# A change to a kernel

A Trainium2 kernel in Tile for eight cores. Each change is traced through the code before it is run; then its result is given, and at the end why.

## The inputs

From the reference program:

~~~python
kernel_name = 'mk_sandwich_d1_jaxref_r4_b998a3'
~~~

The reference program's inputs, by name, type and shape, before any split over the cores:

~~~text
L0_attn_x: bfloat16 [2, 2048, 256]
L0_attn_in_proj_W: bfloat16 [2048, 256]
L0_attn_in_proj_b: bfloat16 [2048]
L0_attn_conv_w: bfloat16 [512, 4]
L0_attn_conv_b: bfloat16 [512]
L0_attn_dyn_W: bfloat16 [96, 512]
L0_attn_dyn_b: bfloat16 [96]
L0_attn_dt_c: bfloat16 [32]
L0_attn_selB_W: bfloat16 [64, 512]
L0_attn_selC_W: bfloat16 [64, 512]
L0_attn_seldt_W: bfloat16 [32, 512]
L0_attn_beta_W: bfloat16 [32, 512]
L0_attn_beta_b: bfloat16 [32]
L0_attn_rg_W: bfloat16 [32, 512]
L0_attn_rg_b: bfloat16 [32]
L0_attn_ug_W: bfloat16 [32, 512]
L0_attn_ug_b: bfloat16 [32]
L0_attn_Q_W: bfloat16 [1024, 512]
L0_attn_out_W: bfloat16 [256, 512]
L0_attn_D: bfloat16 [512]
L0_attn_rms_w: bfloat16 [256]
L0_attn_gn_w: bfloat16 [512]
L0_attn_gn_b: bfloat16 [512]
L0_ffn_Wr: bfloat16 [256, 8]
L0_ffn_W1: bfloat16 [8, 256, 1024]
L0_ffn_b1: bfloat16 [8, 1024]
L0_ffn_W2: bfloat16 [8, 1024, 256]
L0_ffn_b2: bfloat16 [8, 256]
~~~

## The kernel

This version passes the check below. Parts that the changes do not touch are left out, as marked.

~~~python
import numpy as np
import concourse.bass as bass
import concourse.tile as tile
from concourse import mybir
F32 = mybir.dt.float32
BF = mybir.dt.bfloat16
U32 = mybir.dt.uint32
AF = mybir.ActivationFunctionType
OP = mybir.AluOpType
AX = mybir.AxisListType
P = 128
H = 32
GROUPS = [list(range(8))]
def input_shard_spec():
    return {}
def _bitrev7(i):
    return int(format(i, "07b")[::-1], 2)
def _tables():
    ident = np.eye(P, dtype=np.float32)
    perm = np.zeros((P, P), np.float32)
    for i in range(P):
        perm[i, _bitrev7(i)] = 1.0
# ... lines 23 to 27 left out
    import ml_dtypes
    constb = np.concatenate([ident, perm, -ident], axis=1).astype(ml_dtypes.bfloat16)
    h = np.arange(H, dtype=np.float32)
    rope = (np.float32(1.0) / np.power(np.float32(10000.0), h / np.float32(H))).astype(np.float32)
    per = np.zeros((8, P, 240), np.float32)
    for core in range(8):
        q, b = core % 4, core // 4
        t = (q * 512 + np.arange(512, dtype=np.float32)).reshape(P, 4)
        per[core, :, :128] = (t[:, :, None] * rope[None, None, :]).reshape(P, 128)
        per[core, :, 128] = 0.0 if q == 0 else 1.0
        per[core, :, 129 + q] = 1.0
        for r in range(8):
            per[core, :, 133 + r] = 1.0 if r // 4 == b else 0.0
        for r in range(8):
            per[core, :, 144 + r] = 1.0 if r // 4 == b and r % 4 < q else 0.0
        for k in range(3):
            if k >= q:
                per[core, :, 152 + 24 * k:152 + 24 * k + 4] = 1.0
                per[core, :, 152 + 24 * k + 16:152 + 24 * k + 20] = 1.0
    return constb, gavg, per
def kernel(tc, ins, outs):
    nc = tc.nc
    V, S, T, G = nc.vector, nc.scalar, nc.tensor, nc.gpsimd
    out = outs[0]
    A = {k[len("L0_attn_"):]: v for k, v in ins.items() if k.startswith("L0_attn_")}
    Ff = {k[len("L0_ffn_"):]: v for k, v in ins.items() if k.startswith("L0_ffn_")}
    constb_np, const_np, per_np = _tables()
    constb_d = nc.inline_tensor(constb_np, name="constb")
    const_d = nc.inline_tensor(const_np, name="constt")
    per_d = nc.inline_tensor(per_np.reshape(8 * P, 240), name="pert")
    def tt(o, a, b, op, eng=V):
        return eng.tensor_tensor(o, a, b, op)
    def bc(ap, axis, n):
        ap = ap.unsqueeze(axis)
        shp = list(ap.shape)
        shp[axis] = n
        return ap.broadcast_to(shp)
    from contextlib import ExitStack
    with ExitStack() as st:
        one = st.enter_context(tc.sbuf_pool(name="one", bufs=1))
# ... lines 68 to 70 left out
        ps = [pst_.enter_context(tc.psum_pool(name="ps", bufs=8))]
        def sb(shape, dt, name, pool=one, tag=None):
            return pool.tile(shape, dt, name=name, tag=tag or name)
        def pst(shape, dt, name="psb"):
            return ps[0].tile(shape, dt, name=name, tag="psb")
        def mm(o, l, r, first, last):
            T.matmul(o, l, r, start=first, stop=last)
        constb = sb([P, 384], BF, "constb")
        nc.scalar.dma_start(out=constb[:], in_=constb_d[:, :])
        cwn = sb([P, 4, 4], BF, "cwn")
        nc.scalar.dma_start(out=cwn[:], in_=A["conv_w"][:, :].rearrange("(p t) j -> p t j", t=4))
        wnat = sb([P, 12, 256], BF, "wnat", tag="a8")
        wnz = sb([P, 4, 256], BF, "wnz", tag="zs")
        def wload(q, g):
            q.dma_start(out=wnz[:] if g == 0 else wnat[:, 4 * g - 4:4 * g, :],
                        in_=A["in_proj_W"][512 * g:512 * g + 512, :].rearrange("(n p) k -> p n k", p=P))
        wload(nc.scalar, 3)
        pid = nc.sync.partition_id()
        ecn = sb([P, 1], F32, "ecn")
        V.memset(ecn[:], float(np.e))
        ngc = sb([P, 1], F32, "ngc")
        V.memset(ngc[:], -1.0)
        eps = sb([P, 2], F32, "eps")
        V.memset(eps[:, 0:1], 1e-11)
        V.memset(eps[:, 1:2], 1e-5)
        warm = sb([1, 1], F32, "warm")
        S.activation(warm[:], eps[0:1, 1:2], AF.Abs_reciprocal_sqrt)
        xf = A["x"].flatten_outer_dims() if hasattr(A["x"], "flatten_outer_dims") else A["x"][:, :, :].flatten_outer_dims()
        xs = sb([P, 4, 256], BF, "xs")
        nc.sync.dma_start(out=xs[:], in_=xf[bass.ds(pid * 512, 512), :].rearrange("(c r) d -> c r d", r=4))
        xh = sb([4, 256], BF, "xh")
        hoff = (pid * 512 + 4092) % 4096
        nc.sync.dma_start(out=xh[:], in_=xf[bass.ds(hoff, 4), :])
        bz = A["in_proj_b"]
        rmsn = sb([2, P], BF, "rmsn")
        parn = sb([P, 6, 4], BF, "parn")
        bkr = sb([1, 1024], BF, "bkr")
        NS = 352
        brow = sb([1, NS], BF, "brow")
        V.memset(brow[:], 0.0)
        dtrow = sb([1, 32], BF, "dtrow")
        nc.gpsimd.dma_start(out=rmsn[:], in_=A["rms_w"][:].rearrange("(k p) -> k p", p=P))
        for n, src in [(5, bz[1536:2048]), (0, A["conv_b"][:])]:
            nc.gpsimd.dma_start(out=parn[:, n, :], in_=src.rearrange("(p t) -> p t", t=4))
        nc.gpsimd.dma_start(out=bkr[:], in_=bz[512:1536].unsqueeze(0))
        nc.gpsimd.dma_start(out=brow[0:1, 0:32], in_=A["dyn_b"][0:32].unsqueeze(0))
        nc.gpsimd.dma_start(out=brow[0:1, 64:96], in_=A["beta_b"][:].unsqueeze(0))
        nc.gpsimd.dma_start(out=brow[0:1, 96:128], in_=A["rg_b"][:].unsqueeze(0))
        nc.gpsimd.dma_start(out=brow[0:1, 128:160], in_=A["ug_b"][:].unsqueeze(0))
        nc.gpsimd.dma_start(out=brow[0:1, 160:224], in_=A["dyn_b"][32:96].unsqueeze(0))
        nc.gpsimd.dma_start(out=dtrow[:], in_=A["dt_c"][:].unsqueeze(0))
        for n, src in [(4, bz[0:512]), (1, A["D"][:]), (2, A["gn_w"][:]), (3, A["gn_b"][:])]:
            nc.gpsimd.dma_start(out=parn[:, n, :], in_=src.rearrange("(p t) -> p t", t=4))
        wload(nc.sync, 1)
        wload(nc.sync, 2)
        per = sb([P, 240], F32, "per")
        nc.sync.dma_start(out=per[:], in_=per_d[bass.ds(pid * P, P), :])
        snat = sb([P, 3, 512], BF, "snat", tag="e4")
        row = 0
        for w, lo, hi in [("dyn_W", 0, 32), ("seldt_W", 0, 32), ("beta_W", 0, 32), ("rg_W", 0, 32),
                          ("ug_W", 0, 32), ("dyn_W", 32, 96), ("selB_W", 0, 32), ("selB_W", 32, 64), ("selC_W", 0, 64)]:
            n, o = row // 128, row % 128
            nc.sync.dma_start(out=snat[o:o + hi - lo, n, :], in_=A[w][lo:hi, :])
            row += hi - lo
        wload(nc.sync, 0)
        qnat = sb([P, 8, 512], BF, "qnat", tag="b8")
        for g in range(2):
            nc.sync.dma_start(out=qnat[:, 4 * g:4 * g + 4, :],
                              in_=A["Q_W"][512 * g:512 * g + 512, :].rearrange("(n p) k -> p n k", p=P))
        onat = sb([P, 2, 512], BF, "onat", tag="g2")
        nc.sync.dma_start(out=onat[:], in_=A["out_W"][:, :].rearrange("(n p) k -> p n k", p=P))
        gavg_t = sb([P, 128], F32, "gavg")
        nc.sync.dma_start(out=gavg_t[:], in_=const_d[:, :])
        gavg = gavg_t[:]
        wr = sb([P, 2, 8], BF, "wr")
        nc.sync.dma_start(out=wr[:], in_=Ff["Wr"][:, :].rearrange("(k p) e -> p k e", p=P))
        b1n = sb([64, 128], BF, "b1n")
        nc.sync.dma_start(out=b1n[:], in_=Ff["b1"][:, :].rearrange("e (f p) -> (e f) p", p=P))
        ident = constb[:, 0:128]
        perm = constb[:, 128:256]
        nident = constb[:, 256:384]
        ones_r = sb([1, P], BF, "ones_r")
        V.memset(ones_r[:], 1.0)
        ones_c = sb([P, 1], BF, "ones_c")
        V.memset(ones_c[:], 1.0)
        par = sb([P, 6, 4], F32, "par")
        PIX = {"cb": 0, "D": 1, "gw": 2, "gb": 3, "bz": 4, "bv": 5}
        rmsp = sb([P, 2], F32, "rmsp")
        def pc(nm, k):
            return par[:, PIX[nm], k:k + 1]
        WT = sb([P, 2, 4, 512], BF, "WT", tag="WT8")
        def wgroup(g):
            src = wnz[:] if g == 0 else wnat[:, g - 4:g, :]
            res = []
            for kk in range(2):
                p1 = pst([P, 4, 128], BF)
                for n in range(4):
                    T.transpose(p1[:, n, :], src[:, n, kk * 128:(kk + 1) * 128], ident)
                res.append(p1)
            return g, res
        def wevac(gr, engs):
            g, res = gr
            for kk in range(2):
                p1 = res[kk]
                if g in (0, 12):
                    gi = 0 if g == 0 else 3
                    engs[kk](WT[:, kk, gi, :].rearrange("p (t q) -> p q t", t=4),
                             p1[:].rearrange("p n (q t) -> p (n q) t", t=4))
                else:
                    h0 = 16 if g == 8 else 0
                    for i in range(2):
                        engs[kk](WT[:, kk, 1 + i, :].rearrange("p (d h) -> p h d", h=H)[:, h0:h0 + 16, :],
                                 p1[:].rearrange("p n (h d i) -> p i (n h) d", h=4, i=2)[:, i, :, :])
        def keep(rhs, n):
            pw = pst([P, 512], F32)
            for _ in range(n):
                mm(pw[:, 0:rhs.shape[-1]], ident, rhs, True, True)
        keep(constb[:], 3)
        p1 = pst([P, 2], BF)
        T.transpose(p1[:], rmsn[:], ident[0:2, 0:2])
        S.copy(rmsp[:], p1[:])
        cw = sb([P, 4, 4], F32, "cw")
        V.tensor_copy(cw[:], cwn[:])
        diag = sb([P, 4, 4, P], BF, "diag", tag="d4")
        for t in range(4):
            for j in range(4):
                if j == 3 or (j == 2 and t % 2 == 1):
                    S.activation(diag[:, j, t, :], ident, AF.Copy, scale=cw[:, t, j:j + 1])
                else:
                    V.tensor_scalar(diag[:, j, t, :], ident, cw[:, t, j:j + 1], None, OP.mult)
        w12 = wgroup(12)
        wevac(w12, (S.copy, S.copy))
        keep(constb[:], 4)
        V.tensor_copy(par[:, 5], parn[:, 5])
        V.tensor_copy(par[:, 0], parn[:, 0])
        st6 = sb([P, 4, 6], F32, "st6")
        mv = sb([P, 4, 2], F32, "mv")
        mvh = sb([4, 2], F32, "mvh")
        st6h = sb([4, 6], F32, "st6h")
        rs8 = sb([P, 2, 4], F32, "rs8")
        rsh = sb([4, 1], F32, "rsh")
        xn = sb([P, 4, 256], BF, "xn", tag="h2")
        xnh = sb([4, 256], BF, "xnh")
        def xnorm(r):
            V.tensor_scalar(xn[:, r, :], xs[:, r, :], mv[:, r, 0:1], rs8[:, 0, r:r + 1], OP.subtract, OP.mult)
        for r in range(4):
            V.bn_stats(st6[:, r, :], xs[:, r, :])
            V.bn_aggr(mv[:, r, :], st6[:, r, :])
            S.activation(rs8[:, 0, r:r + 1], mv[:, r, 1:2], AF.Abs_reciprocal_sqrt, bias=eps[:, 0:1], scale=1.0 + 1e-6)
            if r >= 2:
                xnorm(r - 2)
        V.bn_stats(st6h[:], xh[:])
        xnorm(2)
        xnorm(3)
        V.bn_aggr(mvh[:], st6h[:])
        S.activation(rsh[:], mvh[:, 1:2], AF.Abs_reciprocal_sqrt, bias=eps[0:4, 0:1], scale=1.0 + 1e-6)
        V.tensor_scalar(xnh[:], xh[:], mvh[:, 0:1], rsh[:], OP.subtract, OP.mult)
        S.activation(rs8[:, 1, :], mv[:, :, 1], AF.Abs_reciprocal_sqrt, bias=eps[:, 1:2])
        w4 = wgroup(4)
        w8 = wgroup(8)
        xnT = sb([P, 2, 512], BF, "xnT")
        for kk in range(2):
            p1 = pst([P, 512], BF)
            for r in range(4):
                T.transpose(p1[:, r * 128:(r + 1) * 128], xn[:, r, kk * 128:(kk + 1) * 128], ident)
            if kk == 0:
                S.activation(xnT[:, kk, :], p1[:], AF.Copy, scale=rmsp[:, kk:kk + 1])
            else:
                V.tensor_scalar(xnT[:, kk, :], p1[:], rmsp[:, kk:kk + 1], None, OP.mult)
        xhT = sb([P, 2, 4], BF, "xhT")
        p1 = pst([P, 2, 4], BF)
        for kk in range(2):
            T.transpose(p1[:, kk, :], xnh[:, kk * 128:(kk + 1) * 128], ident[0:4, 0:4])
        for kk in range(2):
            V.tensor_scalar(xhT[:, kk, :], p1[:, kk, :], rmsp[:, kk:kk + 1], None, OP.mult)
        S.activation(warm[:], eps[0:1, 1:2], AF.Silu)
        Vp = sb([P, 4, 7, 130], BF, "Vp", tag="v4")
        p2 = pst([P, 4, 4], F32)
        for t in range(4):
            for kk in range(2):
                mm(p2[:, t, :], WT[:, kk, 3, t * 128:(t + 1) * 128], xhT[:, kk, :], kk == 0, kk == 1)
        for t in range(4):
            V.tensor_scalar(Vp[:, t, 3:7, 0], p2[:, t, :], pc("bv", t), per[:, 128:129], OP.add, OP.mult)
        uT = sb([P, 4, 512], BF, "uT")
        for t in range(4):
            p1 = pst([P, 512], F32)
            for kk in range(2):
                mm(p1[:], WT[:, kk, 3, t * 128:(t + 1) * 128], xnT[:, kk, :], kk == 0, kk == 1)
            pv = p1[:].rearrange("p (r c) -> p r c", r=4)
            if t % 2 == 0:
                S.activation(Vp[:, t, 3:7, 1:129], pv, AF.Identity, bias=pc("bv", t))
            else:
                V.tensor_scalar(Vp[:, t, 3:7, 1:129], pv, pc("bv", t), None, OP.add)
            V.tensor_copy(Vp[:, t, 0:3, 1:129], Vp[:, t, 4:7, 0:128])
        sT = sb([P, 4, NS], BF, "sT")
        def sgroup(n, rows):
            p1 = pst([P, 4, 128], BF)
            for t in range(4):
                T.transpose(p1[:, t, 0:rows], snat[0:rows, n, t:512:4], ident[0:rows, 0:rows])
            S.copy(sT[:, :, n * 128:n * 128 + rows], p1[:, :, 0:rows])
        def conv(t):
            p1 = pst([P, 4, 128], F32)
            for j in range(4):
                mm(p1[:], diag[:, j, t, :], Vp[:, t, j:j + 4, 1:129], j == 0, j == 3)
            S.activation(uT[:, t, :], p1[:].rearrange("p r c -> p (r c)"), AF.Silu, bias=pc("cb", t))
        conv(0)
        sgroup(0, 128)
        conv(1)
        sgroup(1, 128)
        sgroup(2, 96)
        wevac(w4, (V.tensor_copy, V.tensor_copy))
        wevac(w8, (V.tensor_copy, V.tensor_copy))
        w0 = wgroup(0)
        wevac(w0, (V.tensor_copy, V.tensor_copy))
        bkc = sb([1, 2, 512], BF, "bkc")
        for i in range(2):
            G.tensor_copy(bkc[:, i, :].rearrange("o (d h) -> o h d", h=H), bkr[:].rearrange("o (h d i) -> o i h d", h=H, i=2)[:, i])
        Kt = sb([P, 2, 4, 512], BF, "Kt", tag="a8")
        def kproj(r):
            for i in range(2):
                p1 = pst([P, 512], F32)
                mm(p1[:], ones_r[:], bkc[:, i, :], True, False)
                for kk in range(2):
                    mm(p1[:], xnT[:, kk, r * 128:(r + 1) * 128], WT[:, kk, 1 + i, :], False, kk == 1)
                S.copy(Kt[:, i, r, :], p1[:])
        pdt = pst([P, H], F32)
        mm(pdt[:], ones_r[:], dtrow[:], True, True)
        dtc = sb([P, H], F32, "dtc")
        pst_.close()
        pst_ = st.enter_context(ExitStack())
        php = pst_.enter_context(tc.psum_pool(name="php", bufs=1))
        ps[0] = pst_.enter_context(tc.psum_pool(name="ps1", bufs=4))
        hps = php.tile([P, 4, 512], F32, name="hps", tag="hps")
        for r in range(4):
            mm(hps[:, r, 0:NS], ones_r[:], brow[:], True, False)
        for t in range(4):
            if t < 2:
                conv(t + 2)
            for r in range(4):
                mm(hps[:, r, 0:NS], uT[:, t, r * 128:(r + 1) * 128], sT[:, t, :], False, t == 3)
        ao = sb([P, 2, 4, H], F32, "ao")
        sdt = sb([P, 4, H], F32, "sdt")
        gts = sb([P, 4, 96], F32, "gts")
        hp2 = sb([P, 4, 128], F32, "hp2", tag="hp")
        S.activation(dtc[:], pdt[:], AF.Softplus)
        S.activation(ao[:, 0], hps[:, :, 0:32], AF.Softplus)
        S.activation(sdt[:], hps[:, :, 32:64], AF.Softplus)
        S.copy(hp2[:], hps[:, :, 224:352])
        S.activation(gts[:], hps[:, :, 64:160], AF.Tanh, scale=0.5)
        for r in range(4):
            kproj(r)
        ut = sb([P, 4, 512], BF, "ut", tag="u4")
        for r in range(4):
            p1 = pst([P, 512], BF)
            for t in range(4):
                T.transpose(p1[:, t * 128:(t + 1) * 128], uT[:, t, r * 128:(r + 1) * 128], ident)
            S.copy(ut[:, r, :].rearrange("p (a t h) -> p h a t", t=4, h=H), p1[:].rearrange("p (t h a) -> p h a t", t=4, h=H))
        big = sb([P, 16384], BF, "big", tag="big")
        S5 = big[:, 0:6144].rearrange("p (s r c) -> p s r c", s=3, r=4)
        YY = big[:, 6144:12288].rearrange("p (q i j c) -> p q i j c", q=2, i=2, j=3)
        L128 = big[:, 12288:15360].rearrange("p (i j c) -> p i j c", i=2, j=3)
        sa1 = big[:, 15360:16384].rearrange("p (i c) -> p i c", i=2)
        def hs(name, tag=None):
            return sb([P, 4, H], F32, "h_" + name, tag="h_" + (tag or name))
        G.tensor_scalar(gts[:], gts[:], 0.5, 0.5, OP.mult, OP.add)
        alpha = ao[:, 0]
        beta, rg, ug = gts[:, :, 0:32], gts[:, :, 32:64], gts[:, :, 64:96]
# ... lines 338 to 340 left out
        om = hs("om")
        tt(om[:], hps[:, :, 160:192], per[:, 0:128].rearrange("p (r h) -> p r h", r=4), OP.add)
        tt(ao[:, 1], hps[:, :, 192:224], om[:], OP.add)
        den = hs("den")
        V.scalar_tensor_tensor(den[:], ao[:, 1], -1.0, ao[:, 1], OP.mult, OP.max)
        V.scalar_tensor_tensor(den[:], den[:], 1e-4, alpha, OP.add, OP.add)
        V.reciprocal(den[:], den[:])
        dt = hs("dt")
        tt(dt[:], den[:], bc(dtc[:], 1, 4), OP.mult)
        tt(dt[:], dt[:], sdt[:], OP.add)
        aw = sb([P, 2, 4, H], F32, "aw")
        V.scalar_tensor_tensor(aw[:], ao[:], 0.5, bc(dt[:], 1, 2), OP.mult, OP.mult)
        sq = sb([P, 2, 4, H], F32, "sq")
        tt(sq[:], aw[:], aw[:], OP.mult)
        qq = hs("qq")
        V.scalar_tensor_tensor(qq[:], sq[:, 0], 1.0, sq[:, 1], OP.add, OP.add)
        det = hs("det")
        V.scalar_tensor_tensor(det[:], aw[:, 0], 2.0, qq[:], OP.mult, OP.add)
        num = sb([P, 2, 4, H], F32, "num")
        lam = hs("lam")
# ... lines 361 to 367 left out
        tt(bst[:, :, 2], b1_[:], sB[:, :, 1, :], OP.mult, G)
        G.tensor_scalar(num[:, 1], aw[:, 1], 2.0, None, OP.mult)
        G.tensor_scalar(num[:, 0], qq[:], -1.0, 2.0, OP.mult, OP.add)
        V.reciprocal(det[:], det[:])
        G.tensor_scalar(lam[:], aw[:, 0], -1.0, 1.0, OP.mult, OP.add)
        tt(lam[:], lam[:], lam[:], OP.mult, G)
        tt(lam[:], lam[:], sq[:, 1], OP.add, G)
        G.tensor_scalar(lam[:], lam[:], 1e-19, None, OP.max)
        a12 = sb([P, 2, 4, H], F32, "a12")
        tt(a12[:], num[:], bc(det[:], 1, 2), OP.mult)
        for a in (1, 0):
            tt(gcf[:, :, 3 * a:3 * a + 3, :], bst[:], bc(a12[:, a], 2, 3), OP.mult)
        S.copy(gcf[:, :, 8:10, :], a12[:].rearrange("p a r h -> p r a h"))
        tt(lam[:], lam[:], det[:], OP.mult, G)
        lnl = hs("lnl", "qq")
        S.activation(lnl[:], lam[:], AF.Ln)
        vp = hs("vp", "b0")
        vq = hs("vq", "b1")
        gv = hs("gv", "lam")
        gb = hs("gb", "den")
        tt(gb[:], beta, ug, OP.mult, G)
        tt(vp[:], lnl[:], rg, OP.mult, G)
        S.activation(vp[:], vp[:], AF.Exp)
        G.tensor_scalar(vp[:], vp[:], -1.0, 1.0, OP.mult, OP.add)
        G.tensor_scalar(vp[:], vp[:], 1e-6, None, OP.max)
        S.activation(vq[:], vp[:], AF.Abs_reciprocal_sqrt)
        tt(gb[:], vp[:], gb[:], OP.mult, G)
        tt(gv[:], gb[:], vq[:], OP.mult, G)
        tt(gcf[:, :, 6, :], gv[:], sB[:, :, 0, :], OP.mult, G)
        tt(gcf[:, :, 7, :], gv[:], sB[:, :, 1, :], OP.mult, G)
        tt(S5[:, 1], Kt[:, 0], Kt[:, 1], OP.mult)
        tt(S5[:, 0], Kt[:, 0], Kt[:, 0], OP.mult)
        for r in range(4):
            S.activation(S5[:, 2, r, :], Kt[:, 1, r, :], AF.Square)
        for i in range(2):
            for r in range(4):
                tt(Kt[:, i, r, :], Kt[:, i, r, :], ut[:, r, :], OP.mult, G)
        def cf(i):
            return bc(gcf[:, :, i, :], 2, 16)
        def v4(ap):
            return ap.rearrange("p r (d h) -> p r d h", h=H)
        X = sb([P, 2, 3, 4, 512], BF, "X", tag="s24")
        def leaf(s, c):
            t = scw.tile([P, 4, 512], BF, name="lf", tag="wk")
            tt(v4(t[:]), v4(S5[:, s]), cf(c), OP.mult)
            return t
        def msum(i, j, terms):
            for r in range(4):
                p1 = pst([P, 512], F32)
                for n, (l, x) in enumerate(terms):
                    rhs = bc(gcf[:, r, x, :], 1, 16) if isinstance(x, int) else x[:, r, :].rearrange("p (d h) -> p d h", h=H)
                    mm(p1[:].rearrange("p (d h) -> p d h", h=H), l, rhs, n == 0, n == len(terms) - 1)
                S.copy(X[:, i, j, r, :], p1[:])
        pst_.close()
        pst_ = st.enter_context(ExitStack())
        ps[0] = pst_.enter_context(tc.psum_pool(name="ps3", bufs=8))
        t3 = leaf(1, 4)
        t0 = leaf(0, 0)
        msum(0, 0, [(ident, 8), (ident, t3), (nident, t0)])
        t5 = leaf(2, 2)
        msum(1, 1, [(ident, 8), (nident, t3), (nident, t5)])
        t2 = leaf(1, 1)
        t1 = leaf(0, 3)
        msum(0, 1, [(ident, 9), (nident, t2), (nident, t1)])
        t4 = leaf(2, 5)
        msum(1, 0, [(ident, t4), (nident, t2), (nident, 9)])
        for i in range(2):
            tt(v4(X[:, i, 2]), v4(Kt[:, i]), cf(6 + i), OP.mult)
        cfq = sb([P, 2, 4, 512], BF, "cfq", tag="a8")
        for i in range(2):
            for r in range(4):
                G.tensor_copy(cfq[:, i, r, :].rearrange("p (h d) -> p h d", h=H), bc(sC[:, r, i, :], 2, 16))
        def cprod(x2, x1):
            ta = scw.tile([P, 2, 3, 512], BF, name="ca", tag="wk")
            tb = scw.tile([P, 2, 3, 512], BF, name="cb", tag="wk")
            tt(ta[:], bc(x2[:, :, 0, :], 2, 3), bc(x1[:, 0, :, :], 1, 2), OP.mult)
            tt(tb[:, :, 0:2], bc(x2[:, :, 1, :], 2, 2), bc(x1[:, 1, 0:2, :], 1, 2), OP.mult)
            tt(tb[:, :, 2], x2[:, :, 1, :], bc(x1[:, 1, 2, :], 1, 2), OP.mult)
            return ta, tb
        IJ = [(i, j) for j in range(3) for i in range(2)]
        Y1 = [YY[:, 0], YY[:, 1]]
        for p in range(2):
# ... lines 450 to 452 left out
            for i, j in IJ:
                p1 = acc[i, j] = pst([P, 512], F32)
                mm(p1[:], ident, ta[:, i, j, :], True, False)
                if j == 2:
                    mm(p1[:], ident, x2[:, i, 2, :], False, False)
            for i, j in IJ:
                mm(acc[i, j][:], ident, tb[:, i, j, :], False, True)
                (V.tensor_copy if p == 1 and i == 1 else S.copy)(Y1[p][:, i, j, :], acc[i, j][:])
        keep(Y1[1][:, 0, 0, :], 8)
        Ls = {128: L128}
        ta, tb = cprod(Y1[1], Y1[0])
        acc = {}
        for i, j in IJ:
            p1 = acc[i, j] = pst([P, 4, 128], F32)
            for t in range(4):
                sl = slice(t * 128, (t + 1) * 128)
                mm(p1[:, t, :], ta[:, i, j, sl], perm, t == 0, False)
                if j == 2:
                    mm(p1[:, t, :], Y1[1][:, i, 2, sl], perm, False, False)
        for i, j in IJ:
            p1 = acc[i, j]
            for t in range(4):
                mm(p1[:, t, :], tb[:, i, j, t * 128:(t + 1) * 128], perm, False, t == 3)
            (S.copy if i == 0 else V.tensor_copy)(Ls[128][:, i, j, :].rearrange("p (c t) -> p t c", t=4), p1[:])
        def combine(dst, x2, x1, n, dt):
            ta = scr.tile([P, 2, 3, n], dt, name="ca", tag="cl")
            tb = scr.tile([P, 2, 3, n], dt, name="cb", tag="cl")
            tt(ta[:], bc(x2[:, :, 0, :], 2, 3), bc(x1[:, 0, :, :], 1, 2), OP.mult)
            tt(tb[:], bc(x2[:, :, 1, :], 2, 3), bc(x1[:, 1, :, :], 1, 2), OP.mult)
            tt(ta[:, :, 2, :], ta[:, :, 2, :], x2[:, :, 2, :], OP.add)
            tt(dst, ta[:], tb[:], OP.add)
        n = 128
        while n > 1:
            m = n // 2
            dtp = BF if m > 16 else F32
            Ls[m] = sb([P, 2, 3, 4 * m], dtp, "L%d" % m)
            combine(Ls[m][:], Ls[n][:, :, :, 4 * m:8 * m], Ls[n][:, :, :, 0:4 * m], 4 * m, dtp)
            n = m
        every = sb([P, 8, 24], F32, "every")
        with tc.collective(replica_groups=GROUPS, shared_outs=[every[:]], sems=1) as cc:
            (recv,) = cc.sems
            cc.remote_dma_broadcast_einops(every[:], Ls[1][:].rearrange("p a b c -> p (a b c)"), remote_sem=recv, repeat="R p f -> S p R f")
            cc.wait_inc(recv, 16, acquire=[every[:]])
        QT = sb([P, 4, 2, 512], BF, "QT", tag="QT8")
        for t in range(4):
            for hf in range(2):
                p1 = pst([P, 4, 128], BF)
                for n in range(4):
                    T.transpose(p1[:, n, :], qnat[:, 4 * hf + n, t:512:4], ident)
                S.copy(QT[:, t, :, 256 * hf:256 * hf + 256].rearrange("p i (n q) -> p i n q", n=4),
                       p1[:].rearrange("p n (q i) -> p i n q", i=2))
        V.tensor_copy(par[:, 1:5], parn[:, 1:5])
        qt = sb([P, 2, 4, 512], BF, "qt", tag="b8")
        for r in range(4):
            for i in range(2):
                p1 = pst([P, 512], F32)
                for t in range(4):
                    mm(p1[:], uT[:, t, r * 128:(r + 1) * 128], QT[:, t, i, :], t == 0, t == 3)
                S.copy(qt[:, i, r, :], p1[:])
        zs = sb([P, 4, 512], BF, "zs")
        for t in range(4):
            p1 = pst([P, 512], F32)
            for kk in range(2):
                mm(p1[:], WT[:, kk, 0, t * 128:(t + 1) * 128], xnT[:, kk, :], kk == 0, kk == 1)
            S.activation(zs[:, t, :], p1[:], AF.Silu, bias=pc("bz", t))
        OWT = sb([P, 4, 256], BF, "OWT")
        for hf in range(2):
            p1 = pst([P, 4, 128], BF)
            for t in range(4):
                T.transpose(p1[:, t, :], onat[:, hf, t:512:4], ident)
            S.copy(OWT[:, :, hf * 128:(hf + 1) * 128], p1[:])
        Du = sb([P, 4, 512], BF, "Du", tag="d4")
        for t in range(4):
            G.tensor_scalar(Du[:, t, :], uT[:, t, :], pc("D", t), None, OP.mult)
        rsb = sb([P, 2, 4], BF, "rsb")
        rsl = sb([P, 4], F32, "rsl")
        G.tensor_copy(rsb[:, 0], rs8[:, 1])
        tt(rsl[:], rs8[:, 1], rsb[:, 0], OP.subtract, G)
        dgx = sb([P, 2, 4, P], BF, "dgx", tag="hp")
        for r in range(4):
            G.tensor_scalar(dgx[:, 0, r, :], ident, rs8[:, 1, r:r + 1], None, OP.mult)
            G.tensor_scalar(dgx[:, 1, r, :], ident, rsl[:, r:r + 1], None, OP.mult)
        for i in range(2):
# ... lines 536 to 542 left out
        def apply_small(dst, M, s, nn):
            pr = scr.tile([P, 3, 2, nn], F32, name="pr", tag="pr")
            V.tensor_copy(pr[:, 2], M[:, :, 2, :])
            tt(pr[:, 0:2], M[:, :, 0:2, :].rearrange("p i j n -> p j i n"), bc(s, 2, 2), OP.mult)
            with nc.allow_low_precision(reason="three-term sum rounded once"):
                V.tensor_reduce(dst, pr[:].rearrange("p k i n -> p i n k"), AX.X, OP.add)
# ... lines 549 to 554 left out
        def apply(dst, M, s, nn, dt):
            ta = scr.tile([P, 2, nn], dt, name="aa", tag="cl")
            tb = scr.tile([P, 2, nn], dt, name="ab", tag="cl")
            tt(ta[:], M[:, :, 0, :], bc(s[:, 0, :], 1, 2), OP.mult)
            tt(tb[:], M[:, :, 1, :], bc(s[:, 1, :], 1, 2), OP.mult)
            tt(ta[:], ta[:], M[:, :, 2, :], OP.add)
            tt(dst, ta[:], tb[:], OP.add)
# ... lines 562 to 575 left out
        def app(r, M, s):
            ta = scw.tile([P, 2, 512], BF, name="aa", tag="wk")
            tb = scw.tile([P, 2, 512], BF, name="ab", tag="wk")
# ... lines 579 to 588 left out
        def yprod(r):
            y = scw.tile([P, 2, 512], BF, name="yp", tag="wk")
            tt(y[:], qt[:, :, r, :], sn[:, r], OP.mult, G if r == 1 else V)
            yp[r] = y
# ... lines 593 to 646 left out
        for t in (0, 1, 2, 3):
            g1 = scw.tile([P, 512], BF, name="g1", tag="wk")
# ... lines 649 to 655 left out
        def ln_stats(src, tagn):
            s6 = scr.tile([P, 6], F32, name="s6", tag="s6" + tagn)
            m2 = scr.tile([P, 2], F32, name="m2", tag="m2" + tagn)
            V.bn_stats(s6[:], src)
            V.bn_aggr(m2[:], s6[:])
            rr = scr.tile([P, 1], F32, name="rr", tag="rr" + tagn)
            S.activation(rr[:], m2[:, 1:2], AF.Abs_reciprocal_sqrt, bias=eps[:, 1:2])
            return m2, rr
# ... lines 664 to 666 left out
        def ln_coef(src, tagn):
            m2, rr = ln_stats(src, tagn)
            nb = scr.tile([P, 1], F32, name="nb", tag="nb" + tagn)
            V.scalar_tensor_tensor(nb[:], m2[:, 0:1], -1.0, rr[:], OP.mult, OP.mult)
            return rr, nb
        off = sb([P, 4], F32, "off")
        def lna(r):
            m2, rr = ln_stats(ops_[r], "a%d" % r)
            V.scalar_tensor_tensor(x2[:, r, :], ops_[r], rr[:], xs[:, r, :], OP.mult, OP.add)
            tt(off[:, r:r + 1], m2[:, 0:1], rr[:], OP.mult, G)
        def lnb(r):
            rr, nb = ln_coef(x2[:, r, :], "b%d" % r)
            S.activation(xl2[:, r, :], x2[:, r, :], AF.Identity, scale=rr[:], bias=nb[:])
# ... lines 680 to 697 left out
        for kk in range(2):
            V.tensor_scalar(pool_s[:, kk:kk + 1], pq[kk][:], 1.0 / 2048.0, None, OP.mult)
        pl = pst([P, 8], F32)
        for kk in range(2):
# ... lines 702 to 710 left out
        for kk in range(2):
# ... lines 712 to 717 left out
        p1 = pst([P, 64], BF)
# ... lines 719 to 744 left out
        for k in range(2):
# ... lines 746 to 750 left out
            w = scw.tile([P, 8, 256], BF, name="W2r", tag="wk")
# ... lines 752 to 760 left out
        ps[0] = st.enter_context(tc.psum_pool(name="ps2", bufs=4))
        pacc = st.enter_context(tc.psum_pool(name="pacc", bufs=1))
        yo = [pacc.tile([P, 512], F32, name="yo%d" % r, tag="yo%d" % r)[:, 0:256] for r in range(4)]
        done = [0, 0, 0, 0]
        def second(r, upto):
            while done[r] < upto:
                k, f = divmod(done[r], 8)
                mm(yo[r], hT[:, k, f, r * 128:(r + 1) * 128], W2s[:, k, f, :], False, done[r] == 15)
                done[r] += 1
# ... lines 770 to 785 left out
        eo = [sb([P, 8, 256], BF, "eo%d" % r, tag=tg) for r, tg in enumerate(("u4", "v4", "zs", "b8"))]
        of = out[:, :, :].flatten_outer_dims().rearrange("(R c r) d -> c R r d", R=8, r=4)
        with tc.collective(replica_groups=GROUPS, shared_outs=[e[:] for e in eo], sems=4) as cc:
            for r in range(4):
                second(r, 16)
                m2, rr = ln_stats(yo[r], "c%d" % r)
                nb = scr.tile([P, 1], F32, name="nb", tag="nbc%d" % r)
                V.scalar_tensor_tensor(nb[:], m2[:, 0:1], rr[:], off[:, r:r + 1], OP.mult, OP.add)
                at = scr.tile([P, 256], F32, name="at", tag="cl")
# ... lines 795 to 803 left out
~~~

## The check

Each version is built for the chip and then run in the instruction-level simulator with its race detector on. The run must end, and the outputs must be finite and agree with the reference within bounds. A version can fail by a data race, a semaphore race, a deadlock, NaN or inf, wrong values, a read of memory that it has not written, or a refusal by the build. The simulator fills memory that was never written with NaN and refuses most reads of bytes that still belong to an earlier tile. Tile gives a tile its slot at its first write; tiles of one tag take their slots in the order in which the code first writes them, while other ready work may be reordered; a deadlock over slots is found when the kernel is built.

## Change 1, to the kernel above

~~~diff
--- before.py
+++ after.py
@@ -45,9 +45,19 @@
                 per[core, :, 152 + 24 * k:152 + 24 * k + 4] = 1.0
                 per[core, :, 152 + 24 * k + 16:152 + 24 * k + 20] = 1.0
     return constb, gavg, per
+class _InOrder:
+    def __init__(self, tc, eng):
+        self.tc, self.eng, self.on = tc, eng, True
+    def __getattr__(self, name):
+        f = getattr(self.eng, name)
+        if not self.on:
+            return f
+        def call(*a, **k):
+            return self.tc.keep_in_program_order(f(*a, **k))
+        return call
 def kernel(tc, ins, outs):
     nc = tc.nc
-    V, S, T, G = nc.vector, nc.scalar, nc.tensor, nc.gpsimd
+    V, S, T, G = (_InOrder(tc, e) for e in (nc.vector, nc.scalar, nc.tensor, nc.gpsimd))
     out = outs[0]
     A = {k[len("L0_attn_"):]: v for k, v in ins.items() if k.startswith("L0_attn_")}
     Ff = {k[len("L0_ffn_"):]: v for k, v in ins.items() if k.startswith("L0_ffn_")}
@@ -84,7 +94,6 @@
         def wload(q, g):
             q.dma_start(out=wnz[:] if g == 0 else wnat[:, 4 * g - 4:4 * g, :],
                         in_=A["in_proj_W"][512 * g:512 * g + 512, :].rearrange("(n p) k -> p n k", p=P))
-        wload(nc.scalar, 3)
         pid = nc.sync.partition_id()
         ecn = sb([P, 1], F32, "ecn")
         V.memset(ecn[:], float(np.e))
@@ -121,6 +130,7 @@
         nc.gpsimd.dma_start(out=dtrow[:], in_=A["dt_c"][:].unsqueeze(0))
         for n, src in [(4, bz[0:512]), (1, A["D"][:]), (2, A["gn_w"][:]), (3, A["gn_b"][:])]:
             nc.gpsimd.dma_start(out=parn[:, n, :], in_=src.rearrange("(p t) -> p t", t=4))
+        wload(nc.sync, 3)
         wload(nc.sync, 1)
         wload(nc.sync, 2)
         per = sb([P, 240], F32, "per")
@@ -171,6 +181,8 @@
         def wevac(gr, engs):
             g, res = gr
             for kk in range(2):
+                if engs[kk] is None:
+                    continue
                 p1 = res[kk]
                 if g in (0, 12):
                     gi = 0 if g == 0 else 3
@@ -186,9 +198,6 @@
             for _ in range(n):
                 mm(pw[:, 0:rhs.shape[-1]], ident, rhs, True, True)
         keep(constb[:], 3)
-        p1 = pst([P, 2], BF)
-        T.transpose(p1[:], rmsn[:], ident[0:2, 0:2])
-        S.copy(rmsp[:], p1[:])
         cw = sb([P, 4, 4], F32, "cw")
         V.tensor_copy(cw[:], cwn[:])
         diag = sb([P, 4, 4, P], BF, "diag", tag="d4")
@@ -198,11 +207,10 @@
                     S.activation(diag[:, j, t, :], ident, AF.Copy, scale=cw[:, t, j:j + 1])
                 else:
                     V.tensor_scalar(diag[:, j, t, :], ident, cw[:, t, j:j + 1], None, OP.mult)
-        w12 = wgroup(12)
-        wevac(w12, (S.copy, S.copy))
-        keep(constb[:], 4)
-        V.tensor_copy(par[:, 5], parn[:, 5])
-        V.tensor_copy(par[:, 0], parn[:, 0])
+        p1 = pst([P, 2], BF)
+        T.transpose(p1[:], rmsn[:], ident[0:2, 0:2])
+        S.copy(rmsp[:], p1[:])
+        keep(constb[:], 2)
         st6 = sb([P, 4, 6], F32, "st6")
         mv = sb([P, 4, 2], F32, "mv")
         mvh = sb([4, 2], F32, "mvh")
@@ -211,81 +219,107 @@
         rsh = sb([4, 1], F32, "rsh")
         xn = sb([P, 4, 256], BF, "xn", tag="h2")
         xnh = sb([4, 256], BF, "xnh")
-        def xnorm(r):
-            V.tensor_scalar(xn[:, r, :], xs[:, r, :], mv[:, r, 0:1], rs8[:, 0, r:r + 1], OP.subtract, OP.mult)
-        for r in range(4):
+        half = sb([P, 1], F32, "half")
+        V.memset(half[:], -0.5)
+        w12 = wgroup(12)
+        xnT = sb([P, 2, 512], BF, "xnT")
+        def stats(r):
             V.bn_stats(st6[:, r, :], xs[:, r, :])
             V.bn_aggr(mv[:, r, :], st6[:, r, :])
             S.activation(rs8[:, 0, r:r + 1], mv[:, r, 1:2], AF.Abs_reciprocal_sqrt, bias=eps[:, 0:1], scale=1.0 + 1e-6)
-            if r >= 2:
-                xnorm(r - 2)
+        def xnorm(r):
+            V.tensor_scalar(xn[:, r, :], xs[:, r, :], mv[:, r, 0:1], rs8[:, 0, r:r + 1], OP.subtract, OP.mult)
+        stats(0)
+        stats(1)
+        xnorm(0)
+        wevac(w12, (S.copy, None))
+        stats(2)
+        xnorm(1)
+        wevac(w12, (None, S.copy))
+        stats(3)
+        w4 = wgroup(4)
+        xnorm(2)
+        px = [pst([P, 512], BF) for _ in range(2)]
+        def xtr(r):
+            for kk in range(2):
+                T.transpose(px[kk][:, r * 128:(r + 1) * 128], xn[:, r, kk * 128:(kk + 1) * 128], ident)
+        keep(constb[:], 2)
+        xtr(0)
+        xtr(1)
+        xtr(2)
+        wevac(w4, (S.copy, None))
+        xnorm(3)
+        xtr(3)
         V.bn_stats(st6h[:], xh[:])
-        xnorm(2)
-        xnorm(3)
         V.bn_aggr(mvh[:], st6h[:])
-        S.activation(rsh[:], mvh[:, 1:2], AF.Abs_reciprocal_sqrt, bias=eps[0:4, 0:1], scale=1.0 + 1e-6)
-        V.tensor_scalar(xnh[:], xh[:], mvh[:, 0:1], rsh[:], OP.subtract, OP.mult)
-        S.activation(rs8[:, 1, :], mv[:, :, 1], AF.Abs_reciprocal_sqrt, bias=eps[:, 1:2])
-        w4 = wgroup(4)
+        G.tensor_scalar(rsh[:], mvh[:, 1:2], 1.0 + 1e-6, 1e-11, OP.mult, OP.add)
+        tt(rsh[:], rsh[:], half[0:4], OP.pow, G)
+        G.tensor_scalar(xnh[:], xh[:], mvh[:, 0:1], rsh[:], OP.subtract, OP.mult)
         w8 = wgroup(8)
-        xnT = sb([P, 2, 512], BF, "xnT")
-        for kk in range(2):
-            p1 = pst([P, 512], BF)
-            for r in range(4):
-                T.transpose(p1[:, r * 128:(r + 1) * 128], xn[:, r, kk * 128:(kk + 1) * 128], ident)
-            if kk == 0:
-                S.activation(xnT[:, kk, :], p1[:], AF.Copy, scale=rmsp[:, kk:kk + 1])
-            else:
-                V.tensor_scalar(xnT[:, kk, :], p1[:], rmsp[:, kk:kk + 1], None, OP.mult)
-        xhT = sb([P, 2, 4], BF, "xhT")
-        p1 = pst([P, 2, 4], BF)
-        for kk in range(2):
-            T.transpose(p1[:, kk, :], xnh[:, kk * 128:(kk + 1) * 128], ident[0:4, 0:4])
-        for kk in range(2):
-            V.tensor_scalar(xhT[:, kk, :], p1[:, kk, :], rmsp[:, kk:kk + 1], None, OP.mult)
+        S.activation(xnT[:, 0, :], px[0][:], AF.Copy, scale=rmsp[:, 0:1])
+        V.tensor_scalar(xnT[:, 1, :], px[1][:], rmsp[:, 1:2], None, OP.mult)
+        V.tensor_copy(par[:, 5], parn[:, 5])
+        V.tensor_copy(par[:, 0], parn[:, 0])
+        wevac(w4, (None, V.tensor_copy))
         S.activation(warm[:], eps[0:1, 1:2], AF.Silu)
         Vp = sb([P, 4, 7, 130], BF, "Vp", tag="v4")
+        uT = sb([P, 4, 512], BF, "uT")
+        xhT = sb([P, 2, 4], BF, "xhT")
+        def vproj(t, eng):
+            p1 = pst([P, 512], F32)
+            for kk in range(2):
+                mm(p1[:], WT[:, kk, 3, t * 128:(t + 1) * 128], xnT[:, kk, :], kk == 0, kk == 1)
+            pv = p1[:].rearrange("p (r c) -> p r c", r=4)
+            if eng is S:
+                S.activation(Vp[:, t, 3:7, 1:129], pv, AF.Identity, bias=pc("bv", t))
+            else:
+                V.tensor_scalar(Vp[:, t, 3:7, 1:129], pv, pc("bv", t), None, OP.add)
+        def vshift(t):
+            V.tensor_copy(Vp[:, t, 0:3, 1:129], Vp[:, t, 4:7, 0:128])
+        vproj(0, V)
+        vproj(1, S)
+        p3 = pst([P, 2, 4], BF)
+        for kk in range(2):
+            T.transpose(p3[:, kk, :], xnh[:, kk * 128:(kk + 1) * 128], ident[0:4, 0:4])
+        wevac(w8, (S.copy, None))
+        for kk in range(2):
+            V.tensor_scalar(xhT[:, kk, :], p3[:, kk, :], rmsp[:, kk:kk + 1], None, OP.mult)
+        vproj(2, V)
+        vproj(3, S)
         p2 = pst([P, 4, 4], F32)
         for t in range(4):
             for kk in range(2):
                 mm(p2[:, t, :], WT[:, kk, 3, t * 128:(t + 1) * 128], xhT[:, kk, :], kk == 0, kk == 1)
+        ph = sb([P, 4, 4], F32, "ph")
+        tt(ph[:], p2[:], bc(par[:, 5], 2, 4), OP.add)
+        V.tensor_scalar(Vp[:, :, 3:7, 0], ph[:], per[:, 128:129], None, OP.mult)
         for t in range(4):
-            V.tensor_scalar(Vp[:, t, 3:7, 0], p2[:, t, :], pc("bv", t), per[:, 128:129], OP.add, OP.mult)
-        uT = sb([P, 4, 512], BF, "uT")
-        for t in range(4):
-            p1 = pst([P, 512], F32)
-            for kk in range(2):
-                mm(p1[:], WT[:, kk, 3, t * 128:(t + 1) * 128], xnT[:, kk, :], kk == 0, kk == 1)
-            pv = p1[:].rearrange("p (r c) -> p r c", r=4)
-            if t % 2 == 0:
-                S.activation(Vp[:, t, 3:7, 1:129], pv, AF.Identity, bias=pc("bv", t))
-            else:
-                V.tensor_scalar(Vp[:, t, 3:7, 1:129], pv, pc("bv", t), None, OP.add)
-            V.tensor_copy(Vp[:, t, 0:3, 1:129], Vp[:, t, 4:7, 0:128])
+            vshift(t)
         sT = sb([P, 4, NS], BF, "sT")
         def sgroup(n, rows):
             p1 = pst([P, 4, 128], BF)
             for t in range(4):
                 T.transpose(p1[:, t, 0:rows], snat[0:rows, n, t:512:4], ident[0:rows, 0:rows])
-            S.copy(sT[:, :, n * 128:n * 128 + rows], p1[:, :, 0:rows])
+            V.tensor_copy(sT[:, :, n * 128:n * 128 + rows], p1[:, :, 0:rows])
         def conv(t):
             p1 = pst([P, 4, 128], F32)
             for j in range(4):
                 mm(p1[:], diag[:, j, t, :], Vp[:, t, j:j + 4, 1:129], j == 0, j == 3)
             S.activation(uT[:, t, :], p1[:].rearrange("p r c -> p (r c)"), AF.Silu, bias=pc("cb", t))
+        sgroup(0, 128)
+        wevac(w8, (None, S.copy))
         conv(0)
-        sgroup(0, 128)
-        conv(1)
         sgroup(1, 128)
         sgroup(2, 96)
-        wevac(w4, (V.tensor_copy, V.tensor_copy))
-        wevac(w8, (V.tensor_copy, V.tensor_copy))
-        w0 = wgroup(0)
-        wevac(w0, (V.tensor_copy, V.tensor_copy))
+        conv(1)
         bkc = sb([1, 2, 512], BF, "bkc")
         for i in range(2):
             G.tensor_copy(bkc[:, i, :].rearrange("o (d h) -> o h d", h=H), bkr[:].rearrange("o (h d i) -> o i h d", h=H, i=2)[:, i])
+        G.tensor_scalar(rs8[:, 1, :], mv[:, :, 1], 1e-5, None, OP.add)
+        tt(rs8[:, 1, :], rs8[:, 1, :], half[:].broadcast_to([P, 4]), OP.pow, G)
         Kt = sb([P, 2, 4, 512], BF, "Kt", tag="a8")
+        big = sb([P, 16384], BF, "big", tag="big")
+        S5 = big[:, 0:6144].rearrange("p (s r c) -> p s r c", s=3, r=4)
         def kproj(r):
             for i in range(2):
                 p1 = pst([P, 512], F32)
@@ -293,6 +327,7 @@
                 for kk in range(2):
                     mm(p1[:], xnT[:, kk, r * 128:(r + 1) * 128], WT[:, kk, 1 + i, :], False, kk == 1)
                 S.copy(Kt[:, i, r, :], p1[:])
+            S.activation(S5[:, 2, r, :], Kt[:, 1, r, :], AF.Square)
         pdt = pst([P, H], F32)
         mm(pdt[:], ones_r[:], dtrow[:], True, True)
         dtc = sb([P, H], F32, "dtc")
@@ -316,17 +351,10 @@
         S.activation(ao[:, 0], hps[:, :, 0:32], AF.Softplus)
         S.activation(sdt[:], hps[:, :, 32:64], AF.Softplus)
         S.copy(hp2[:], hps[:, :, 224:352])
+        kproj(0)
         S.activation(gts[:], hps[:, :, 64:160], AF.Tanh, scale=0.5)
-        for r in range(4):
+        for r in range(1, 4):
             kproj(r)
-        ut = sb([P, 4, 512], BF, "ut", tag="u4")
-        for r in range(4):
-            p1 = pst([P, 512], BF)
-            for t in range(4):
-                T.transpose(p1[:, t * 128:(t + 1) * 128], uT[:, t, r * 128:(r + 1) * 128], ident)
-            S.copy(ut[:, r, :].rearrange("p (a t h) -> p h a t", t=4, h=H), p1[:].rearrange("p (t h a) -> p h a t", t=4, h=H))
-        big = sb([P, 16384], BF, "big", tag="big")
-        S5 = big[:, 0:6144].rearrange("p (s r c) -> p s r c", s=3, r=4)
         YY = big[:, 6144:12288].rearrange("p (q i j c) -> p q i j c", q=2, i=2, j=3)
         L128 = big[:, 12288:15360].rearrange("p (i j c) -> p i j c", i=2, j=3)
         sa1 = big[:, 15360:16384].rearrange("p (i c) -> p i c", i=2)
@@ -379,6 +407,14 @@
             tt(gcf[:, :, 3 * a:3 * a + 3, :], bst[:], bc(a12[:, a], 2, 3), OP.mult)
         S.copy(gcf[:, :, 8:10, :], a12[:].rearrange("p a r h -> p r a h"))
         tt(lam[:], lam[:], det[:], OP.mult, G)
+        ut = sb([P, 4, 512], BF, "ut", tag="u4")
+        for r in range(4):
+            p1 = pst([P, 512], BF)
+            for t in range(4):
+                T.transpose(p1[:, t * 128:(t + 1) * 128], uT[:, t, r * 128:(r + 1) * 128], ident)
+            S.copy(ut[:, r, :].rearrange("p (a t h) -> p h a t", t=4, h=H), p1[:].rearrange("p (t h a) -> p h a t", t=4, h=H))
+        def kut(r):
+            tt(Kt[:, 0, r, :], Kt[:, 0, r, :], ut[:, r, :], OP.mult, G)
         lnl = hs("lnl", "qq")
         S.activation(lnl[:], lam[:], AF.Ln)
         vp = hs("vp", "b0")
@@ -386,22 +422,21 @@
         gv = hs("gv", "lam")
         gb = hs("gb", "den")
         tt(gb[:], beta, ug, OP.mult, G)
+        tt(S5[:, 1], Kt[:, 0], Kt[:, 1], OP.mult)
+        tt(S5[:, 0], Kt[:, 0], Kt[:, 0], OP.mult)
         tt(vp[:], lnl[:], rg, OP.mult, G)
         S.activation(vp[:], vp[:], AF.Exp)
+        kut(0)
         G.tensor_scalar(vp[:], vp[:], -1.0, 1.0, OP.mult, OP.add)
         G.tensor_scalar(vp[:], vp[:], 1e-6, None, OP.max)
         S.activation(vq[:], vp[:], AF.Abs_reciprocal_sqrt)
         tt(gb[:], vp[:], gb[:], OP.mult, G)
+        kut(1)
         tt(gv[:], gb[:], vq[:], OP.mult, G)
         tt(gcf[:, :, 6, :], gv[:], sB[:, :, 0, :], OP.mult, G)
         tt(gcf[:, :, 7, :], gv[:], sB[:, :, 1, :], OP.mult, G)
-        tt(S5[:, 1], Kt[:, 0], Kt[:, 1], OP.mult)
-        tt(S5[:, 0], Kt[:, 0], Kt[:, 0], OP.mult)
-        for r in range(4):
-            S.activation(S5[:, 2, r, :], Kt[:, 1, r, :], AF.Square)
-        for i in range(2):
-            for r in range(4):
-                tt(Kt[:, i, r, :], Kt[:, i, r, :], ut[:, r, :], OP.mult, G)
+        kut(2)
+        kut(3)
         def cf(i):
             return bc(gcf[:, :, i, :], 2, 16)
         def v4(ap):
@@ -431,8 +466,11 @@
         msum(0, 1, [(ident, 9), (nident, t2), (nident, t1)])
         t4 = leaf(2, 5)
         msum(1, 0, [(ident, t4), (nident, t2), (nident, 9)])
-        for i in range(2):
+        tt(Kt[:, 1], Kt[:, 1], ut[:], OP.mult)
+        for i in (1, 0):
             tt(v4(X[:, i, 2]), v4(Kt[:, i]), cf(6 + i), OP.mult)
+        for e in (V, S, T, G):
+            e.on = False
         cfq = sb([P, 2, 4, 512], BF, "cfq", tag="a8")
         for i in range(2):
             for r in range(4):
@@ -493,6 +531,7 @@
             (recv,) = cc.sems
             cc.remote_dma_broadcast_einops(every[:], Ls[1][:].rearrange("p a b c -> p (a b c)"), remote_sem=recv, repeat="R p f -> S p R f")
             cc.wait_inc(recv, 16, acquire=[every[:]])
+        wevac(wgroup(0), (S.copy, S.copy))
         QT = sb([P, 4, 2, 512], BF, "QT", tag="QT8")
         for t in range(4):
             for hf in range(2):
~~~

### Trace

1. Hunks in order.
- `_InOrder` wraps V, S, T, G, so each traced instruction goes through `keep_in_program_order` until `e.on = False`.
- `wload(nc.scalar, 3)` becomes `wload(nc.sync, 3)` (`wnat`, tag `a8`).
- `wevac` skips a `None` entry.
- The `rmsn` transpose moves behind `diag`; `w12` moves and `keep` shrinks to 2.
- Norm and transpose are interleaved per r. New tiles are `half`, `px`, `p3`, `ph`. The halo `rsh`/`xnh` go to G with `OP.pow`.
- V projection is split into `vproj`/`vshift`; `sgroup` evacuates on V; `rs8[:, 1]` goes to G.
- `big`/`S5` move up and the Square goes into `kproj`. `ut` moves down.
- `Kt[:, 0]` is multiplied on G by `kut`; `Kt[:, 1]` on V after the `msum` calls.
- `wgroup(0)` moves behind the collective.

2. Wrapper. `on`, `tc`, `eng` are instance attributes, so `__getattr__` sees only engine methods. `vproj(t, eng)` tests `eng is S`, and S is the same wrapper object in the closure. `tt(..., eng=V)` binds the wrapped V. DMAs use `nc.sync` and the like directly, so they are not pinned. The loop `for e in (V, S, T, G): e.on = False` reaches all four objects.

3. Weights. `wnat[:, 8:12]` is filled by `wload(nc.sync, 3)`, `0:4` by 1 and `4:8` by 2. `wgroup(12)` reads `src = wnat[:, 8:12]`, written under that name. The next `a8` tile, `Kt`, is first written in `kproj`, after groups 12, 4 and 8 are transposed. This closes.

4. PSUM slots of `ps` (8 bufs), in first-write order: keep 1; rmsn 2; keep 3; w12 4, 5; w4 6, 7; keep 8 (`px` exists but is unwritten); px 9, 10; w8 11, 12; vproj(0) 13; vproj(1) 14; p3 15; vproj(2) 16; vproj(3) 17; p2 18; sgroup(0) 19; conv(0) 20; sgroup(1) 21; sgroup(2) 22; conv(1) 23; pdt 24.
Can a pinned engine wait on a slot freed later in the text? Taking n to wait for n-8 at worst: px0 (9) then needs keep 1. w8[1] (12) needs w12[0], freed by `wevac(w12, (S.copy, None))` above. p3 (15) needs w4[1], freed by `wevac(w4, (None, V.tensor_copy))`, above it. sgroup(0) (19) needs w8[0], evacuated after p3. conv(0) (20) needs w8[1], and `wevac(w8, (None, S.copy))` stands just before `conv(0)`. Every release precedes its taker in the text, so no cycle arises here.

5. Pool switch. `pst_.close()` follows `mm(pdt...)`, but `S.activation(dtc[:], pdt[:], AF.Softplus)` stands after the first writes of `hps` and after conv(2), conv(3). Before the change S could run that Softplus early. Now S is pinned as conv(2) Silu, conv(3) Silu, dtc; T is pinned as `hps` bias matmuls, conv(2) and so on.
If `hps` took the bank of `pdt`, T would wait for dtc, dtc for conv(2)'s Silu, and that for T: a cycle. Which bank is `pdt` in? Under rotation tile 24 sits in slot 7, the last of eight. `php` is opened first with four banks and `ps1` holds the other four. Slot 7 then falls in `ps1`'s fourth slot, first wanted by kproj(0)'s second tile, after conv(2), conv(3) and kproj(0)'s first. dtc precedes kproj on S, so that wait ends. Under another free-slot choice, or a wait for the whole closed pool, the cycle would be real. The printed lines do not fix the choice.

6. Norm. `stats(r)` precedes `xnorm(r)` on V. `xtr(0..3)` write the four 128-column quarters of both `px` tiles, and the reads into `xnT` follow `xtr(3)`. The transposes only overwrite: the Trainium skill's PSUM page says a 2-byte transpose never accumulates, so two interleaved banks are harmless. `rmsp` is written by S before it is read as a scale.

7. Halo on G. `rsh` = var*(1+1e-6)+1e-11, then raised to `half` = -0.5, which V's memset writes on all 128 partitions. This equals the old reciprocal square root. All operands are in SBUF on partitions 0..3; the PSUM page bars GpSimd from PSUM only, and none is used. G to G stays on the same partitions, and Tile sets the semaphores. The skill does not say whether GpSimd takes `pow`; that remains an open legality point. `rs8[:, 1]` is (var+1e-5)^-0.5 with `half` broadcast to [P,4], the old value, read only later, by `rsb`, `rsl` and `dgx`.

8. V projection. `ph` adds `p2` (PSUM, [P,4,4]) to `bc(par[:, 5], 2, 4)`, giving bias[t] across the four halo columns; one PSUM input only. Multiplying by `per[:, 128:129]` gives the old (p2+b)*flag. It lands in `Vp[:, :, 3:7, 0]`, and `vshift(t)` then reads `Vp[:, t, 4:7, 0:128]`, column 0 included. Rows 3:7 columns 1:129 come from `vproj`. conv reads rows 0:7, columns 1:129, all written. `par[:, 5]` is copied before `vproj(0)` and `par[:, 0]` before `conv(0)`.

9. WT groups. g=4 fills heads 0:16 and g=8 heads 16:32 of `WT[:, kk, 1 + i]`. w4 kk 0 and 1 and w8 kk 0 and 1 are each evacuated once. `kproj` comes after all four.

10. K chain. `kproj(r)` squares `Kt[:, 1, r]` into `S5[:, 2, r]` while Kt still lacks `ut`, as before. V writes `S5[:, 1]` and `S5[:, 0]` before `kut(0)` in the text, so G's overwrite of `Kt[:, 0]` is a write after read that Tile tracks. `kut(0..3)` covers all r. `tt(Kt[:, 1], Kt[:, 1], ut[:], OP.mult)` covers the other half before `X[:, 1, 2]`, and the loop `(1, 0)` keeps `cf(6 + i)` paired. `big` gets its slot earlier; its tag has one user in the printed lines.

11. `ut` under ps1 (4 bufs). Its tiles follow the eight kproj tiles, each freed by its own S.copy above. S is pinned with `gcf` 8:10 first, which needs V's `a12`; V needs `hps` and results of S and G from earlier text. Reused `h_` tags (`lnl` on `qq`, `gb` on `den`, `gv` on `lam`) are first written after the printed last reads of the old names. Lines 338 to 340 and 361 to 367 are left out.

12. `wgroup(0)` late. `wnz` keeps tag `zs` until its transposes; `zs` is first written by the later Silu, whose matmuls read `WT[:, kk, 0]` from this evacuation. No earlier printed line reads gi 0. Two ps3 slots are taken and freed by S.copy with nothing held, and S is no longer pinned there.

13. Space grows by `half` and `ph`, under 200 bytes per partition.

14. Weighing. Values agree, and each moved read has its writer. The riskiest access is the pinned read of `pdt` after `hps` starts. Under rotation it closes because `pdt` is the twenty-fourth tile, in slot 7, outside `hps`. A slot cycle found at build is the main alternative, then a refusal of `pow`. The forecast is a pass with moderate confidence.

Verdict before the run: it passes the check (chance of passing: 64 in 100).

### Result

The version deadlocked.

~~~text
concourse.bass_interp.DeadlockException: Deadlock detected!
Tile Du_1014 (needed by I-1015, InstTensorScalarPtr from kernel.py::565) is waiting for a slot of tag 'd4' of pool 'one' (bufs=1); all of that tag's slots are held by diag_187.
If the tiles on a line above must be live at the same time, raise bufs= for their tag or give some of them another tag.
Core 0, ins I-381, BassTilePoolBoundary (release boundary of pool ps) from kernel.py::334 deadlocked waiting for instruction I-425, InstActivation from kernel.py::56 to complete in instruction I-381
Core 0, ins I-382, BassTilePoolBoundary (alloc boundary of pool php) from kernel.py::336 deadlocked waiting for instruction I-381, BassTilePoolBoundary (release boundary of pool ps) from kernel.py::334 to complete in instruction I-382
Core 0, ins I-385, BassTilePoolBoundary (alloc boundary of pool ps1) from kernel.py::337 deadlocked waiting for instruction I-381, BassTilePoolBoundary (release boundary of pool ps) from kernel.py::334 to complete in instruction I-385
Core 0, ins I-389, InstMatmult from kernel.py::56 deadlocked waiting for instruction I-382, BassTilePoolBoundary (alloc boundary of pool php) from kernel.py::336 to complete in instruction I-389
Core 0, ins I-390, InstMatmult from kernel.py::56 deadlocked waiting for instruction I-382, BassTilePoolBoundary (alloc boundary of pool php) from kernel.py::336 to complete in instruction I-390
Core 0, ins I-390, InstMatmult from kernel.py::56 deadlocked waiting for instruction I-389, InstMatmult from kernel.py::56 to start in instruction I-390
Core 0, ins I-391, InstMatmult from kernel.py::56 deadlocked waiting for instruction I-390, InstMatmult from kernel.py::56 to start in instruction I-391
Core 0, ins I-391, InstMatmult from kernel.py::56 deadlocked waiting for instruction I-389
~~~

## Trying a fix

Step 5 found this fault: its wait for the whole closed pool is real. Boundary I-381 of `ps` waits for activation I-425, the pinned `dtc` Softplus; I-382 opens `php` only afterwards, holding matmul I-389. Putting the Softplus ahead of `pst_.close()` would break this cycle; the message is cut.

~~~diff
--- before.py
+++ after.py
@@ -332,4 +332,5 @@
         mm(pdt[:], ones_r[:], dtrow[:], True, True)
         dtc = sb([P, H], F32, "dtc")
+        S.activation(dtc[:], pdt[:], AF.Softplus)
         pst_.close()
         pst_ = st.enter_context(ExitStack())
@@ -348,5 +349,4 @@
         gts = sb([P, 4, 96], F32, "gts")
         hp2 = sb([P, 4, 128], F32, "hp2", tag="hp")
-        S.activation(dtc[:], pdt[:], AF.Softplus)
         S.activation(ao[:, 0], hps[:, :, 0:32], AF.Softplus)
         S.activation(sdt[:], hps[:, :, 32:64], AF.Softplus)
~~~

The Softplus now follows the conv(1) Silu on S and needs only the `pdt` matmul, so every printed reader of `ps` precedes its close. At the second close, the printed readers of `hps` and `ps1` also stand above it. No tile or byte is added. The remaining risks are `pow` on GpSimd and a slot cycle in tag `wk`, whose count is left out; neither looks likely enough to outweigh a pass. Chance of passing: 84 in 100.

The patched version passed the check.

The pass confirms that reading `pdt` before `pst_.close()` removes the deadlock; the patched version was not run on a chip. The patch cures the fault and keeps every hunk of the change. It gives up a place in the order: on S the `dtc` Softplus now stands before the Silus of conv(2) and conv(3). Moving `pdt` and its matmul behind the `hps` tile's conv loop would be another place to mend.

## Why change 1 failed

The message shows this rule at work: by default, the alloc boundary of a later pool on an earlier pool's bytes waits for the release boundary of the whole earlier pool, and that release waits for all of the pool's users, whichever bank the tile holds.

The kernel above also reads `pdt` after the close. There S was free to run the Softplus ahead of the Silus of conv(2) and conv(3), so the release never depended on work in the new pools. The pinning took that freedom away.

The first line of the message, `Du` waiting for `diag` on tag `d4`, is likely a consequence: conv(2) and conv(3), which read `diag`, are stuck.

On a chip. The build stops while the instructions are being ordered, so no program exists and nothing reaches a chip.

The trace in hindsight. Step 5 wrote out the exact cycle, then dismissed it: "Slot 7 then falls in `ps1`'s fourth slot". It assumed that new pools take over the old one's banks slot by slot. "The printed lines do not fix the choice" was true, but the choice of bank did not decide the outcome.

Step 4's slot count agrees with the code as printed, but it covers only waits inside `ps`. Step 14 carried the per-slot assumption into the verdict with "Under rotation it closes".

Step 14 also ranked a refusal of `pow` on G as an alternative. The patched version still has `tt(rsh[:], rsh[:], half[0:4], OP.pow, G)`, so the check accepts it. The space count and the halo arithmetic need no correction.

To carry over. When a change pins engines to program order, find each tile whose reader stands after its pool's close. By default, where the pools opened next lie on the closed pool's bytes, that reader must not be queued behind work that needs them, whichever banks the tile occupies.
